# Attention back half of the fused ViT tower kernel: waits around the output transposes, the shared PSUM bank and the normalised output buffer

A Trainium2 kernel in raw Bass, reviewed for correctness before it was run.

## The reference

~~~python
import numpy as np
import jax
import jax.numpy as jnp
def _softmax(x, axis=-1):
    return jax.nn.softmax(x, axis=axis)
def _gelu(x):
    return jax.nn.gelu(x, approximate=True)
def _silu(x):
    return jax.nn.silu(x)
def _sigmoid(x):
    return jax.nn.sigmoid(x)
def _layernorm(x, axis=-1, eps=1e-05):
    m = jnp.mean(x, axis=axis, keepdims=True)
    v = jnp.var(x, axis=axis, keepdims=True)
    return (x - m) / jnp.sqrt(v + eps)
def _scatter_add(tgt, idx, src, axis=0):
    return tgt.at[idx].add(src)
def _segment_sum(src, seg, n):
    return jax.ops.segment_sum(src, seg, n)
kernel_name = 'mk_vit_tower_d1_tok_img768_r4_f00210'
def setup_inputs(seed: int=0):
    np.random.seed(seed)
    _w = jnp.asarray
    def _rec_inputs():
        import jax
        import jax.numpy as jnp
        _rk = jax.random.key(seed)
        x = -0.000596345 + 1.00056 * jax.random.normal(jax.random.fold_in(_rk, 1), (16, 3, 64, 64), jnp.float32)
        return x
    x = _rec_inputs()
    def _L0_tok_setup():
        import jax, jax.numpy as jnp
        import numpy as np
        B = 16
        IMG = 64
        CH = 3
        EMBED = 64
        GP = 16
        PRE = [1, 2, 4]
        N_LEVELS = 3
        FUSED = EMBED * N_LEVELS
        def hilbert_flat_indices(n):
            t = np.arange(n * n, dtype=np.int64)
            x = np.zeros(n * n, dtype=np.int64)
            y = np.zeros(n * n, dtype=np.int64)
            s = 1
            while s < n:
                rx = 1 & t // 2
                ry = 1 & (t ^ rx)
                swap = ry == 0
                flip = swap & (rx == 1)
                x = np.where(flip, s - 1 - x, x)
                y = np.where(flip, s - 1 - y, y)
                x2 = np.where(swap, y, x)
                y2 = np.where(swap, x, y)
                x, y = (x2, y2)
                x = x + s * rx
                y = y + s * ry
                t = t // 4
                s *= 2
            return y * n + x
        def _level(x, idx, W, b, p, gp):
            Bsz, C, H, _ = x.shape
            h = H // p
            t = x.reshape(Bsz, C, h, p, h, p).transpose(0, 2, 4, 3, 5, 1).reshape(Bsz, h * h, p * p * C)
            t = t[:, idx]
            t = t.reshape(Bsz, h * h // gp, gp * p * p * C)
            return t @ W.T + b
        def _interp_linear(x, n_out):
            L = x.shape[1]
            pos = (jnp.arange(n_out, dtype=jnp.float32) + 0.5) * (L / n_out) - 0.5
            pos = jnp.clip(pos, 0.0, L - 1)
            i0 = jnp.floor(pos).astype(jnp.int32)
            i1 = jnp.minimum(i0 + 1, L - 1)
            w = (pos - i0).astype(x.dtype)
            return x[:, i0] * (1.0 - w)[None, :, None] + x[:, i1] * w[None, :, None]
        key = jax.random.key(seed)
        ks = jax.random.split(key, 9)
        inp = {'x': jax.random.normal(ks[0], (B, CH, IMG, IMG), jnp.float32)}
        for i, p in enumerate(PRE):
            din = CH * p * p * GP
            inp[f'W{i}'] = jax.random.normal(ks[1 + 2 * i], (EMBED, din), jnp.float32) * din ** (-0.5)
            inp[f'b{i}'] = jax.random.normal(ks[2 + 2 * i], (EMBED,), jnp.float32) * 0.02
        inp['Wf'] = jax.random.normal(ks[7], (FUSED, FUSED), jnp.float32) * FUSED ** (-0.5)
        inp['bf'] = jax.random.normal(ks[8], (FUSED,), jnp.float32) * 0.02
        for i, p in enumerate(PRE):
            inp[f'idx{i}'] = jnp.asarray(hilbert_flat_indices(IMG // p), jnp.int32)
        return inp
    _L0_tok_all = _L0_tok_setup()
    _L0_tok_in = {k: v for k, v in _L0_tok_all.items() if k in ('W0', 'b0', 'W1', 'b1', 'W2', 'b2', 'Wf', 'bf', 'idx0', 'idx1', 'idx2')}
    del _L0_tok_all
    def _L0_attn_setup():
        import jax, jax.numpy as jnp
        import numpy as np
        B, S, D, H = (8, 256, 192, 12)
        HS = D // H
        key = jax.random.key(seed)
        k1, k2, k3 = jax.random.split(key, 3)
        x = jax.random.normal(k1, (B, S, D), dtype=jnp.float32)
        W_attn = jax.random.normal(k2, (D, 3 * H * HS), dtype=jnp.float32) * 0.02
        b_attn = jnp.zeros((3 * H * HS,), dtype=jnp.float32)
        W_proj = jax.random.normal(k3, (H * HS, D), dtype=jnp.float32) * 0.02
        b_proj = jnp.zeros((D,), dtype=jnp.float32)
        return {'x': x, 'W_attn': W_attn, 'b_attn': b_attn, 'W_proj': W_proj, 'b_proj': b_proj}
    _L0_attn_all = _L0_attn_setup()
    _L0_attn_in = {k: v for k, v in _L0_attn_all.items() if k in ('W_attn', 'b_attn', 'W_proj', 'b_proj')}
    del _L0_attn_all
    def _L0_ffn_setup():
        import jax, jax.numpy as jnp
        import numpy as np
        DEPTH = 11
        def _fff_forward(inputs, weights_in, weights_out, depth=DEPTH):
            B, S, _ = inputs.shape
            n_nodes = weights_in.shape[0]
            max_index = n_nodes - 1
            all_logits = jnp.einsum('bsd,nd->bsn', inputs, weights_in)
            def step(prev_idx, _):
                sel = jnp.clip(prev_idx, 0, max_index)
                logits = jnp.take_along_axis(all_logits, sel[..., None], axis=-1)[..., 0]
                new_idx = jnp.clip(2 * sel + 1 + (logits > 0).astype(sel.dtype), 0, max_index)
                return (new_idx, (logits, new_idx))
            idx0 = jnp.zeros((B, S), dtype=jnp.int32)
            _, (logits_seq, idx_seq) = jax.lax.scan(step, idx0, None, length=depth - 1)
            logits = jnp.concatenate([jnp.zeros((1, B, S), all_logits.dtype), logits_seq], axis=0)
            node_idx = jnp.concatenate([idx0[None], idx_seq], axis=0)
            act = jax.nn.gelu(logits, approximate=False)
            onehot = jax.nn.one_hot(node_idx, n_nodes, dtype=act.dtype)
            coeff = jnp.einsum('dbs,dbsn->bsn', act, onehot)
            return jnp.einsum('bsn,nd->bsd', coeff, weights_out)
        key = jax.random.key(seed)
        k1, k2, k3 = jax.random.split(key, 3)
        B, S, D = (4, 1024, 192)
        n_nodes = 2 * DEPTH - 1
        return {'inputs': jax.random.normal(k1, (B, S, D), dtype=jnp.float32), 'weights_in': jax.random.normal(k2, (n_nodes, D), dtype=jnp.float32), 'weights_out': jax.random.normal(k3, (n_nodes, D), dtype=jnp.float32)}
    _L0_ffn_all = _L0_ffn_setup()
    _L0_ffn_in = {k: v for k, v in _L0_ffn_all.items() if k in ('weights_in', 'weights_out')}
    del _L0_ffn_all
    return {'x': x, 'L0_tok_W0': _L0_tok_in['W0'], 'L0_tok_b0': _L0_tok_in['b0'], 'L0_tok_W1': _L0_tok_in['W1'], 'L0_tok_b1': _L0_tok_in['b1'], 'L0_tok_W2': _L0_tok_in['W2'], 'L0_tok_b2': _L0_tok_in['b2'], 'L0_tok_Wf': _L0_tok_in['Wf'], 'L0_tok_bf': _L0_tok_in['bf'], 'L0_tok_idx0': _L0_tok_in['idx0'], 'L0_tok_idx1': _L0_tok_in['idx1'], 'L0_tok_idx2': _L0_tok_in['idx2'], 'L0_attn_W_attn': _L0_attn_in['W_attn'], 'L0_attn_b_attn': _L0_attn_in['b_attn'], 'L0_attn_W_proj': _L0_attn_in['W_proj'], 'L0_attn_b_proj': _L0_attn_in['b_proj'], 'L0_ffn_weights_in': _L0_ffn_in['weights_in'], 'L0_ffn_weights_out': _L0_ffn_in['weights_out']}
def reference(x, L0_tok_W0, L0_tok_b0, L0_tok_W1, L0_tok_b1, L0_tok_W2, L0_tok_b2, L0_tok_Wf, L0_tok_bf, L0_tok_idx0, L0_tok_idx1, L0_tok_idx2, L0_attn_W_attn, L0_attn_b_attn, L0_attn_W_proj, L0_attn_b_proj, L0_ffn_weights_in, L0_ffn_weights_out):
    import jax
    import jax.numpy as jnp
    def _L0_tok_ref(x, W0, b0, W1, b1, W2, b2, Wf, bf, idx0, idx1, idx2):
        import jax, jax.numpy as jnp
        import numpy as np
        B = 16
        IMG = 64
        CH = 3
        EMBED = 64
        GP = 16
        PRE = [1, 2, 4]
        N_LEVELS = 3
        FUSED = EMBED * N_LEVELS
        def hilbert_flat_indices(n):
            t = np.arange(n * n, dtype=np.int64)
            x = np.zeros(n * n, dtype=np.int64)
            y = np.zeros(n * n, dtype=np.int64)
            s = 1
            while s < n:
                rx = 1 & t // 2
                ry = 1 & (t ^ rx)
                swap = ry == 0
                flip = swap & (rx == 1)
                x = np.where(flip, s - 1 - x, x)
                y = np.where(flip, s - 1 - y, y)
                x2 = np.where(swap, y, x)
                y2 = np.where(swap, x, y)
                x, y = (x2, y2)
                x = x + s * rx
                y = y + s * ry
                t = t // 4
                s *= 2
            return y * n + x
        def _level(x, idx, W, b, p, gp):
            Bsz, C, H, _ = x.shape
            h = H // p
            t = x.reshape(Bsz, C, h, p, h, p).transpose(0, 2, 4, 3, 5, 1).reshape(Bsz, h * h, p * p * C)
            t = t[:, idx]
            t = t.reshape(Bsz, h * h // gp, gp * p * p * C)
            return t @ W.T + b
        def _interp_linear(x, n_out):
            L = x.shape[1]
            pos = (jnp.arange(n_out, dtype=jnp.float32) + 0.5) * (L / n_out) - 0.5
            pos = jnp.clip(pos, 0.0, L - 1)
            i0 = jnp.floor(pos).astype(jnp.int32)
            i1 = jnp.minimum(i0 + 1, L - 1)
            w = (pos - i0).astype(x.dtype)
            return x[:, i0] * (1.0 - w)[None, :, None] + x[:, i1] * w[None, :, None]
        Ws = [(idx0, W0, b0, PRE[0]), (idx1, W1, b1, PRE[1]), (idx2, W2, b2, PRE[2])]
        outs = [_level(x, idx, W, b, p, GP) for idx, W, b, p in Ws]
        n_tokens = outs[0].shape[1]
        outs = [outs[0]] + [_interp_linear(o, n_tokens) for o in outs[1:]]
        y = jnp.concatenate(outs, axis=-1)
        return y @ Wf.T + bf
    def _L0_attn_ref(x, W_attn, b_attn, W_proj, b_proj):
        import jax, jax.numpy as jnp
        import numpy as np
        B, S, D, H = (8, 256, 192, 12)
        HS = D // H
        b, s, d = x.shape
        qkv = (x @ W_attn + b_attn).reshape(b, s, 3, H, HS)
        q, k, v = (qkv[:, :, 0], qkv[:, :, 1], qkv[:, :, 2])
        scale = jnp.sqrt(jnp.asarray(HS, dtype=x.dtype))
        scores = jnp.einsum('bqhd,bkhd->bhqk', q, k) / scale
        causal = jnp.tril(jnp.ones((s, s), dtype=bool))
        scores = jnp.where(causal, scores, -jnp.inf)
        attn = jax.nn.softmax(scores, axis=-1)
        out = jnp.einsum('bhqk,bkhd->bqhd', attn, v).reshape(b, s, H * HS)
        return out @ W_proj + b_proj
    def _L0_ffn_ref(inputs, weights_in, weights_out):
        import jax, jax.numpy as jnp
        import numpy as np
        DEPTH = 11
        def _fff_forward(inputs, weights_in, weights_out, depth=DEPTH):
            B, S, _ = inputs.shape
            n_nodes = weights_in.shape[0]
            max_index = n_nodes - 1
            all_logits = jnp.einsum('bsd,nd->bsn', inputs, weights_in)
            def step(prev_idx, _):
                sel = jnp.clip(prev_idx, 0, max_index)
                logits = jnp.take_along_axis(all_logits, sel[..., None], axis=-1)[..., 0]
                new_idx = jnp.clip(2 * sel + 1 + (logits > 0).astype(sel.dtype), 0, max_index)
                return (new_idx, (logits, new_idx))
            idx0 = jnp.zeros((B, S), dtype=jnp.int32)
            _, (logits_seq, idx_seq) = jax.lax.scan(step, idx0, None, length=depth - 1)
            logits = jnp.concatenate([jnp.zeros((1, B, S), all_logits.dtype), logits_seq], axis=0)
            node_idx = jnp.concatenate([idx0[None], idx_seq], axis=0)
            act = jax.nn.gelu(logits, approximate=False)
            onehot = jax.nn.one_hot(node_idx, n_nodes, dtype=act.dtype)
            coeff = jnp.einsum('dbs,dbsn->bsn', act, onehot)
            return jnp.einsum('bsn,nd->bsd', coeff, weights_out)
        return _fff_forward(inputs, weights_in, weights_out)
    h = _L0_tok_ref(x, L0_tok_W0, L0_tok_b0, L0_tok_W1, L0_tok_b1, L0_tok_W2, L0_tok_b2, L0_tok_Wf, L0_tok_bf, L0_tok_idx0, L0_tok_idx1, L0_tok_idx2)
    h = h + _L0_attn_ref(_layernorm(h, axis=-1), L0_attn_W_attn, L0_attn_b_attn, L0_attn_W_proj, L0_attn_b_proj)
    h = h + _L0_ffn_ref(_layernorm(h, axis=-1), L0_ffn_weights_in, L0_ffn_weights_out)
    return h
_drawn_inputs = setup_inputs
def setup_inputs(seed=0):
    import zlib
    import numpy as np
    out = dict(_drawn_inputs(seed))
    spreads = {'L0_attn_b_attn': (0.0, 0.1), 'L0_attn_b_proj': (0.0, 0.1)}
    factors = {}
    for name, (base, spread) in spreads.items():
        noise = np.random.default_rng([zlib.crc32(name.encode()), seed]).standard_normal(out[name].shape)
        drawn = base * np.exp(spread * noise) if base else spread * noise
        out[name] = jnp.asarray(drawn.astype(out[name].dtype))
    for name, factor in factors.items():
        out[name] = (out[name] * factor).astype(out[name].dtype)
    return out
~~~

## The kernel before

This version passed the check below.

Parts that the change does not touch are left out, as marked.

~~~python
import concourse.bass as bass
from concourse import mybir
from contextlib import ExitStack
B, CH, IMG = 16, 3, 64
GP, EMB = 16, 64
D = 3 * EMB
S = IMG * IMG // GP
P = 128
TT = S // P
NT = B * TT
H, HS = 12, 16
HALF = D // 2
F0, F1, F2 = CH, 4 * CH, 16 * CH
T1, T2 = S // 4, S // 16
NODES = 21
NCO = 32
EPS = 1e-5
PARTS = 3
KQ = 6 * HS
NM = 2 * H
SU = 9
SCALE = 0.25
class Image:
    def __init__(self, pair, off):
        self.pair, self.off = pair, off
        number = off if isinstance(pair, int) else None
        self.first, self.second, self.last = number == 0, number == 1, number == B - 1
    def __add__(self, n):
        return Image(self.pair, self.off + n)
# ... lines 30 to 33 left out
def vit_tower_kernel(nc, x0, x1, x2, ix0, ix1, ix2, w0, w1t, w2t, wft, bcol, bf,
# ... lines 35 to 37 left out
    ALU = mybir.AluOpType
    ACT = mybir.ActivationFunctionType
    AX = mybir.AxisListType
    ctx = ExitStack()
    with ctx:
        def sb(name, shape, dt=fp32):
            return ctx.enter_context(nc.sbuf_tensor(name, shape, dt))
        def sem(name):
            return ctx.enter_context(nc.semaphore(name))
        ID = sb("ID", [P, P])
        IDB = sb("IDB", [P, P], bf16)
        MASKQ = sb("MASKQ", [P, 4, P], bf16)
        MASKK = sb("MASKK", [P, 4, P], bf16)
        SEL = sb("SEL", [NM, H, P], bf16)
# ... lines 52 to 54 left out
        WFS = sb("WFS", [EMB, 3, D])
        WA = sb("WA", [HALF, 2, 3 * D])
        WP = sb("WP", [HALF, 2, D])
        WIN = sb("WIN", [HALF, 2, NODES])
        WEX = sb("WEX", [NCO, D])
        BC = sb("BC", [EMB, 3])
        BFB = sb("BFB", [P, D])
        BQK = sb("BQK", [HALF, 4])
        BV = sb("BV", [P, D])
        BP = sb("BP", [P, D])
# ... lines 65 to 67 left out
        CB = sb("CB", [P, D])
        C0 = sb("C0", [GP * F0, D])
        HT = sb("HT", [P, NT, D])
        ST = sb("ST", [P, NT, 6])
        MV = sb("MV", [P, NT, 2])
        VE = sb("VE", [P, NT])
        SD = sb("SD", [P, NT])
        RSTD = sb("RSTD", [P, NT])
        NMR = sb("NMR", [P, NT])
        XN = sb("XN", [P, TT, D])
        XNT = sb("XNT", [HALF, 2, S])
        PART = [sb(f"PART{i}", [HALF, 4, S], bf16) for i in range(PARTS)]
        RES = sb("RES", [HALF, 4, S])
        VA = [sb(f"VA{i}", [P, TT, H, 32]) for i in range(2)]
        MX = sb("MX", [P, TT, H])
        MP = sb("MP", [P, TT, 2, H], bf16)
        MT = sb("MT", [NM, S], bf16)
        OT = sb("OT", [P, 3, S])
        RC = sb("RC", [P, TT, H])
        ON = sb("ON", [P, TT, D])
        ONT = sb("ONT", [HALF, 2, S])
# ... lines 89 to 91 left out
        CO = sb("CO", [P, NT, NCO])
        with ExitStack() as early:
            tok = lambda name, shape, dt=fp32: early.enter_context(nc.sbuf_tensor(name, shape, dt))
# ... lines 95 to 104 left out
            LH = tok("LH", [P, NT, P])
            RH = tok("RH", [P, B, D])
        QS = [sb(f"QS{i}", [KQ, H, S], bf16) for i in range(2)]
        KS = [sb(f"KS{i}", [KQ, H, S], bf16) for i in range(2)]
        PT = sb("PT", [P, SU, 512])
        X2 = sb("X2", [P, 4, D])
        X2T = [sb(f"X2T{i}", [HALF, 2, P]) for i in range(4)]
        LG = sb("LG", [P, NT, NODES])
        GE = sb("GE", [P, NT, NODES])
        SG = sb("SG", [P, NT, NODES])
        NS = sb("NS", [P, NT, NODES])
        RE = sb("RE", [P, NT, 22])
        QQ = sb("QQ", [P, NT, 10])
        COT = [sb(f"COT{i}", [NCO, P]) for i in range(4)]
        OUTS = sb("OUTS", [P, 4, 2 * D])
        BANK = [ctx.enter_context(nc.psum_tensor(f"bank{i}", [P, 512], fp32)) for i in range(8)]
# ... lines 121 to 134 left out
        st_ps, exp_ok, av_ps, ot_ok = sem("st_ps"), sem("exp_ok"), sem("av_ps"), sem("ot_ok")
        t1_ps, rc_ok, on_ok, t2_ps, ont_ok, pj_ps, h2_ok = [
            sem(n) for n in ("t1_ps", "rc_ok", "on_ok", "t2_ps", "ont_ok", "pj_ps", "h2_ok")]
        st2_ok, mv2_ok, mvh_ok = sem("st2_ok"), sem("mv2_ok"), sem("mvh_ok")
        x2_ok, x2t_ps, x2t_ok, lg_ps, lg_ok, ge_ok, tree = [
# ... lines 140 to 143 left out
        N_CONST = 18
        S_BANK = [0, 1]
        T_BANK = [2, 3]
        O_BANK = [4, 5]
        MA, MB = 6, 7
# ... lines 149 to 228 left out
        def _(act):
# ... lines 230 to 261 left out
            def first_part(b, w):
                act.wait_ge(qk_ps, b.count(2, w + 1))
                if w == 0 and not b.first:
                    act.wait_ge(stored, b.count(16 * PARTS))
                for m in range(2):
# ... lines 267 to 269 left out
            def outputs_t(b):
                act.wait_ge(t2_ps, b.count(1, 1))
                nc.scalar.copy(ONT[:, :, :], BANK[MA][0:HALF, :].rearrange("p (k s) -> p k s", k=2)).then_inc(ont_ok, 1)
            def out_group(b, late):
# ... lines 274 to 279 left out
            def step(b, par, has_front, has_back):
# ... lines 281 to 290 left out
                for v in range(SU):
                    act.wait_ge(st_ps, b.count(SU, v + 1))
                    if has_back and v % 3 == 0:
                        act.wait_ge(av_ps, (b - 1).count(3, v // 3 + 1))
                    nc.scalar.activation(PT[:, v, :], BANK[T_BANK[(SU * par + v) % 2]][:, :], ACT.Exp, scale=SCALE).then_inc(exp_ok, 1)
# ... lines 296 to 298 left out
            front(Image(0, 0))
            first_part(Image(0, 0), 0)
            first_part(Image(0, 0), 1)
            step(Image(0, 0), 0, True, False)
            with act.Fori(0, (B - 2) // 2) as i:
                step(Image(i, 1), 1, True, True)
                step(Image(i, 2), 0, True, True)
            step(Image(0, B - 1), 1, False, True)
            out_group(Image(0, B - 1), True)
            outputs_t(Image(0, B - 1))
            act.wait_ge(var_ok, 2)
            nc.scalar.activation(SD[:, :], VE[:, :], ACT.Sqrt).then_inc(sd_ok, 1)
            for k in range(NT):
                act.wait_ge(x2t_ps, k + 1)
                if k >= 4:
                    act.wait_ge(lg_ps, k - 3)
                nc.scalar.copy(X2T[k % 4][:, :, :], BANK[k % 2][0:HALF, 0:2 * P].rearrange("p (k s) -> p k s", k=2)).then_inc(x2t_ok, 1)
            act.wait_ge(lg_ok, NT // 8)
            nc.scalar.activation(GE[:, :, :], LG[:, :, :], ACT.Gelu).then_inc(ge_ok, 1)
            for k in range(NT):
                act.wait_ge(cot_ps, k + 1)
                if k >= 4:
                    act.wait_ge(o_ps, (k - 4) // 2 + 1)
                nc.scalar.copy(COT[k % 4][:, :], BANK[k % 2][0:NCO, 0:P]).then_inc(cot_ok, 1)
        @block.vector
        def _(dve):
            dve.wait_ge(ld_const, 16 * N_CONST)
            job = 0
            def d_bank():
                return BANK[4 + job % 4]
            dve.wait_ge(g1_in, 16 * (GP // 2))
            nc.vector.tensor_copy(G1R[:, :, :].rearrange("p b (g f) -> p g b f", f=F1), G1[:, :, :].rearrange("p g (b f) -> p g b f", f=F1)).then_inc(g1r_ok, 1)
            for q in range(4):
                dve.wait_ge(pe_d, job + 1)
                nc.vector.tensor_copy(G1T[:, :, 4 * q:4 * q + 4, :],
                                      d_bank()[0:HALF, :].rearrange("p (b g t) -> p g b t", b=4, g=2)).then_inc(dve_d, 1)
                job += 1
            dve.wait_ge(pe_d, job + 1)
            nc.vector.tensor_tensor(CB[:, :], d_bank()[:, 0:D], BFB[:, :], ALU.add).then_inc(dve_d, 1)
            job += 1
            dve.wait_ge(pe_d, job + 1)
            nc.vector.tensor_copy(C0[:, :], d_bank()[0:GP * F0, 0:D]).then_inc(dve_d, 1)
            job += 1
            dve.wait_ge(dve_d, 6)
            for q in range(B // 2):
                dve.wait_ge(pe_d, job + 1)
                nc.vector.tensor_tensor(RH[T1:P, 2 * q:2 * q + 2, :], d_bank()[T1:P, 0:2 * D].rearrange("p (b d) -> p b d", b=2),
                                        CB[T1:P, :].rearrange("p (a d) -> p a d", a=1).broadcast_to([T1, 2, D]), ALU.add).then_inc(dve_d, 1)
                job += 1
            done = 0
            for t in range(TT):
                dve.wait_ge(g0_in[t], 16 * GP)
                nc.vector.tensor_copy(G0R[:, t, :, :].rearrange("p b (g f) -> p g b f", f=F0),
                                      G0[:, t, :, :].rearrange("p g (b f) -> p g b f", f=F0)).then_inc(g0r_ok, 1)
                for q in range(B // 2):
                    dve.wait_ge(pe_d, job + 1)
                    view = HT[:, :, :].rearrange("p (b t) d -> p b t d", t=TT)[:, 2 * q:2 * q + 2, t, :]
                    nc.vector.tensor_copy(view, d_bank()[:, 0:2 * D].rearrange("p (b d) -> p b d", b=2)).then_inc(dve_d, 1)
                    job += 1
                    dve.wait_ge(dve_d, job)
                    for b in (2 * q, 2 * q + 1):
                        nc.vector.bn_stats(ST[:, TT * b + t, :], HT[:, TT * b + t, :]).then_inc(stat, 1)
                        done += 1
            dve.wait_ge(stat, NT)
            for k in range(NT):
                nc.vector.bn_aggr(MV[:, k, :], ST[:, k, :]).then_inc(stat, 1)
            def rstd(round_):
                nc.vector.tensor_scalar(VE[:, :], MV[:, :, 1], EPS, None, ALU.add).then_inc(var_ok, 1)
                dve.wait_ge(sd_ok, round_)
                nc.vector.reciprocal(RSTD[:, :], SD[:, :]).then_inc(rstd_ok, 1)
                dve.wait_ge(rstd_ok, round_)
                nc.vector.scalar_tensor_tensor(NMR[:, :], MV[:, :, 0], -1.0, RSTD[:, :], ALU.mult, ALU.mult).then_inc(nmr_ok, 1)
            dve.wait_ge(stat, 2 * NT)
            rstd(1)
            dve.wait_ge(va_init, 4)
            def norm(b):
                if not b.first:
                    dve.wait_ge(xt_ps, b.count(1))
                for t in range(TT):
                    k = b.count(TT, t)
                    ins = nc.vector.tensor_scalar(XN[:, t, :], HT[:, bass.ds(k, 1), :].rearrange("p a d -> p (a d)"),
                                                  RSTD[:, bass.ds(k, 1)], NMR[:, bass.ds(k, 1)], ALU.mult, ALU.add)
                ins.then_inc(xn_ok, 1)
            def row_max(b, par, u):
                dve.wait_ge(s_ps, b.count(SU, u + 1))
                if u == 0 and not b.first:
                    dve.wait_ge(mp_ok, b.count(1))
                bank = BANK[S_BANK[(SU * par + u) % 2]]
                if u < 3:
                    nc.vector.reduce_max(MX[:, 0, 4 * u:4 * u + 4], bank[:, :].rearrange("p (h k) -> p h k", h=4), AX.X).then_inc(max_ok, 1)
                else:
                    nc.vector.reduce_max(MX[:, 1, 2 * (u - 3):2 * (u - 3) + 2], bank[:, :].rearrange("p (h k) -> p h k", h=2), AX.X).then_inc(max_ok, 1)
            def rest(b, w):
                dve.wait_ge(p0_ok, b.count(2, w + 1))
                if w == 0 and not b.first:
                    dve.wait_ge(p2_ok, b.count(1))
                for m in range(2):
                    ins = nc.vector.scalar_tensor_tensor(RES[:, 2 * w + m, :], BANK[MB][0:HALF, m * S:(m + 1) * S],
                                                         BQK[:, 2 * w + m:2 * w + m + 1], PART[0][:, 2 * w + m, :], ALU.add, ALU.subtract)
                ins.then_inc(r_ok, 1)
            def middle(b):
                dve.wait_ge(r_ok, b.count(2, 2))
                nc.vector.tensor_copy(PART[1][:, :, :], RES[:, :, :]).then_inc(p1_ok, 1)
            def values(b, par):
                dve.wait_ge(v_ps, b.count(1, 1))
                if not (b.first or b.second):
                    dve.wait_ge(av_ps, (b - 1).count(3))
                for t in range(TT):
                    ins = nc.vector.tensor_tensor(VA[par][:, t, :, 0:HS], BANK[MB][:, t * D:(t + 1) * D].rearrange("p (h d) -> p h d", h=H),
                                                  BV[:, :].rearrange("p (h d) -> p h d", h=H), ALU.add)
                ins.then_inc(v_ok, 1)
            def normalise(b, t):
                dve.wait_ge(t1_ps, b.count(2, t + 1))
                o = BANK[MA][:, 0:3 * P].rearrange("p (h c) -> p h c", h=H)
                nc.vector.reciprocal(RC[:, t, :], o[:, :, HS]).then_inc(rc_ok, 1)
                if t == 0 and not b.first:
                    dve.wait_ge(t2_ps, b.count(1))
                dve.wait_ge(rc_ok, b.count(2, t + 1))
                nc.vector.tensor_tensor(ON[:, t, :].rearrange("p (h c) -> p h c", h=H), o[:, :, 0:HS],
                                        RC[:, t, :].rearrange("p (h a) -> p h a", a=1).broadcast_to([P, H, HS]), ALU.mult).then_inc(on_ok, 1)
            def minus_max(b):
                dve.wait_ge(max_ok, b.count(SU, SU))
                if not b.first:
                    dve.wait_ge(mt_ps, b.count(1))
                nc.vector.tensor_scalar(MP[:, :, 0, :], MX[:, :, :], -1.0, None, ALU.mult).then_inc(mh_ok, 1)
                dve.wait_ge(mh_ok, b.count(1, 1))
                nc.vector.scalar_tensor_tensor(MP[:, :, 1, :], MX[:, :, :], -1.0, MP[:, :, 0, :], ALU.mult, ALU.subtract).then_inc(mp_ok, 1)
            def residual(b):
                dve.wait_ge(pj_ps, b.count(1, 1))
                hv = HT[:, bass.ds(b.count(TT), TT), :]
                nc.vector.tensor_tensor(H2[:, :, :], BANK[MA][:, 0:2 * D].rearrange("p (t d) -> p t d", t=2), hv, ALU.add).then_inc(h2_ok, 1)
                dve.wait_ge(h2_ok, b.count(2, 1))
                nc.vector.tensor_tensor(H2[:, :, :], H2[:, :, :], BP[:, :].rearrange("p (a d) -> p a d", a=1).broadcast_to([P, 2, D]),
                                        ALU.add).then_inc(h2_ok, 1)
                dve.wait_ge(h2_ok, b.count(2, 2))
                for t in range(TT):
                    nc.vector.bn_stats(ST2[:, t, :], H2[:, t, :]).then_inc(st2_ok, 1)
                dve.wait_ge(st2_ok, b.count(2, 2))
                nc.vector.tensor_scalar(hv, H2[:, :, :], 1.0, None, ALU.mult)
                for t in range(TT):
                    nc.vector.bn_aggr(MV2[:, t, :], ST2[:, t, :]).then_inc(mv2_ok, 1)
                dve.wait_ge(mv2_ok, b.count(2, 2))
                nc.vector.tensor_scalar(MV[:, bass.ds(b.count(TT), TT), :], MV2[:, :, :], 1.0, None, ALU.mult).then_inc(mvh_ok, 1)
            def step(b, par, has_front, has_back):
                if has_front:
                    norm(b + 1)
                row_max(b, par, 0)
                row_max(b, par, 1)
                row_max(b, par, 2)
                if has_back:
                    normalise(b - 1, 0)
                row_max(b, par, 3)
                if has_front:
                    rest(b + 1, 0)
                row_max(b, par, 4)
                if has_back:
                    normalise(b - 1, 1)
                row_max(b, par, 5)
                if has_front:
                    rest(b + 1, 1)
                    middle(b + 1)
                row_max(b, par, 6)
                row_max(b, par, 7)
                row_max(b, par, 8)
                minus_max(b)
                if has_front:
                    values(b + 1, 1 - par)
                if has_back:
                    residual(b - 1)
            dve.wait_ge(nmr_ok, 1)
            norm(Image(0, 0))
            rest(Image(0, 0), 0)
            rest(Image(0, 0), 1)
            middle(Image(0, 0))
            values(Image(0, 0), 0)
            step(Image(0, 0), 0, True, False)
            with dve.Fori(0, (B - 2) // 2) as i:
                step(Image(i, 1), 1, True, True)
                step(Image(i, 2), 0, True, True)
            step(Image(0, B - 1), 1, False, True)
            normalise(Image(0, B - 1), 0)
            normalise(Image(0, B - 1), 1)
            residual(Image(0, B - 1))
            dve.wait_ge(mvh_ok, B)
            rstd(2)
            dve.wait_ge(nmr_ok, 2)
            for k in range(NT):
                if k >= 4:
                    dve.wait_ge(x2t_ps, k - 3)
                nc.vector.tensor_scalar(X2[:, k % 4, :], HT[:, k, :], RSTD[:, k:k + 1], NMR[:, k:k + 1], ALU.mult, ALU.add).then_inc(x2_ok, 1)
                if k % 8 == 7 and k > 8:
                    g = k // 8 - 1
                    dve.wait_ge(lg_ps, 8 * (g + 1))
                    nc.vector.tensor_copy(LG[:, 8 * g:8 * g + 8, :], BANK[4 + g % 2][:, 0:8 * NODES].rearrange("p (t n) -> p t n", t=8)).then_inc(lg_ok, 1)
            g = NT // 8 - 1
            dve.wait_ge(lg_ps, NT)
            nc.vector.tensor_copy(LG[:, 8 * g:8 * g + 8, :], BANK[4 + g % 2][:, 0:8 * NODES].rearrange("p (t n) -> p t n", t=8)).then_inc(lg_ok, 1)
            links = [0]
            def link(ins):
                links[0] += 1
                ins.then_inc(tree, 1)
                dve.wait_ge(tree, links[0])
            dve.wait_ge(lg_ok, NT // 8)
            nc.vector.tensor_scalar(SG[:, :, :], LG[:, :, :], 0.0, None, ALU.is_gt).then_inc(tree, 1)
            nc.vector.tensor_scalar(NS[:, :, :], LG[:, :, :], 0.0, None, ALU.is_le).then_inc(tree, 1)
            links[0] += 2
            link(nc.vector.memset(RE[:, :, 0:1], 1.0))
            for lo, hi in ((0, 1), (1, 3), (3, 7), (7, 10)):
                kids = RE[:, :, 2 * lo + 1:2 * hi + 1].rearrange("p t (n c) -> p t n c", c=2)
                nc.vector.tensor_tensor(kids[:, :, :, 0], RE[:, :, lo:hi], NS[:, :, lo:hi], ALU.mult).then_inc(tree, 1)
                links[0] += 1
                link(nc.vector.tensor_tensor(kids[:, :, :, 1], RE[:, :, lo:hi], SG[:, :, lo:hi], ALU.mult))
            link(nc.vector.reduce_sum(RE[:, :, 21:22].rearrange("p t a -> p (t a)"), RE[:, :, 15:20], AX.X))
            link(nc.vector.tensor_scalar(RE[:, :, 20:21], RE[:, :, 21:22], -1.0, 6.0, ALU.mult, ALU.add))
            dve.wait_ge(ge_ok, 1)
            nc.vector.tensor_tensor(CO[:, :, 21:32], RE[:, :, 10:21], GE[:, :, 10:21], ALU.mult).then_inc(tree, 1)
            links[0] += 1
            link(nc.vector.tensor_tensor(QQ[:, :, :], RE[:, :, 0:10], GE[:, :, 0:10], ALU.mult))
            kids = CO[:, :, 1:21].rearrange("p t (n c) -> p t n c", c=2)
            nc.vector.tensor_tensor(kids[:, :, :, 0], QQ[:, :, :], NS[:, :, 0:10], ALU.mult).then_inc(co_ok, 1)
            nc.vector.tensor_tensor(kids[:, :, :, 1], QQ[:, :, :], SG[:, :, 0:10], ALU.mult).then_inc(co_ok, 1)
            for k in range(NT // 2):
                dve.wait_ge(o_ps, k + 1)
                if k >= 4:
                    dve.wait_ge(out_ok[k // 2 % 2], 16 * (k // 4))
                nc.vector.tensor_tensor(OUTS[:, k % 4, :], BANK[4 + k % 2][:, 0:2 * D], HT[:, 2 * k:2 * k + 2, :].rearrange("p t d -> p (t d)"),
                                        ALU.add).then_inc(o_ok, 1)
        @block.tensor
        def _(pe):
            pe.wait_ge(ld_const, 16 * N_CONST)
            ja, jd = 0, 0
            def a_bank():
# ... lines 531 to 587 left out
                    bank = a_bank()
                    for j in range(4):
                        b = 4 * q + j
                        ins = nc.tensor.transpose(bank[0:GP * F0, j * P:(j + 1) * P], G0R[:, t, b, :], ID[:, :])
                    ins.then_inc(pe_a, 1)
                    ja += 1
                if t == 0:
                    pe.wait_ge(ld_z2, 16 * B)
                    pe.wait_ge(ld_interp, 16)
                    pe.wait_ge(dve_d, 14)
                for q in range(B // 2):
                    bank = d_bank()
                    pe.wait_ge(act_a, 21 + 4 * t + q // 2 + 1)
                    for j in range(2):
                        b = 2 * q + j
                        ins = nc.tensor.matmul(bank[:, j * D:(j + 1) * D], LH[:, TT * b + t, :], RH[:, b, :], start=True, stop=True)
                    ins.then_inc(pe_d, 1)
                    jd += 1
            pe.wait_ge(act_a, 29)
            pe.wait_ge(dve_d, 30)
            def xn_t(b):
                pe.wait_ge(xn_ok, b.count(1, 1))
                if not (b.first or b.second):
                    pe.wait_ge(mt_ok, (b - 1).count(1))
                for k in range(2):
                    for t in range(TT):
                        ins = nc.tensor.transpose(BANK[MB][0:HALF, k * S + t * P:k * S + (t + 1) * P], XN[:, t, k * HALF:(k + 1) * HALF], ID[:, :])
                ins.then_inc(xt_ps, 1)
            def qk(b, w):
                pe.wait_ge(xnt_ok, b.count(1, 1))
                if w == 1:
                    pe.wait_ge(r_ok, b.count(2, 1))
                for m in range(2):
                    for k in range(2):
                        ins = nc.tensor.matmul(BANK[MB][0:HALF, m * S:(m + 1) * S], WA[:, k, (2 * w + m) * HALF:(2 * w + m + 1) * HALF],
                                               XNT[:, k, :], start=k == 0, stop=k == 1)
                ins.then_inc(qk_ps, 1)
            def v_proj(b):
                pe.wait_ge(r_ok, b.count(2, 2))
                for t in range(TT):
                    for k in range(2):
                        ins = nc.tensor.matmul(BANK[MB][:, t * D:(t + 1) * D], XNT[:, k, t * P:(t + 1) * P], WA[:, k, 2 * D:3 * D],
                                               start=k == 0, stop=k == 1)
                ins.then_inc(v_ps, 1)
            def scores(b, par, u):
                n = SU * par + u
                if b.first:
                    if u >= 2:
                        pe.wait_ge(max_ok, u - 1)
                else:
                    pe.wait_ge(max_ok, b.count(SU, u - 1))
                bank = BANK[S_BANK[n % 2]]
                if u < 3:
                    for j in range(4):
                        h = 4 * u + j
                        nc.tensor.matmul(bank[:, j * P:(j + 1) * P], QS[par][:, h, 0:P], KS[par][:, h, 0:P], start=j == 0, stop=False)
                    nc.tensor.matmul(bank[:, :], IDB[:, :], MASKQ[:, :, :].rearrange("p a k -> p (a k)"), start=False, stop=True).then_inc(s_ps, 1)
                else:
                    for j in range(2):
                        h = 2 * (u - 3) + j
                        nc.tensor.matmul(bank[:, j * S:(j + 1) * S], QS[par][:, h, P:S], KS[par][:, h, :], start=j == 0, stop=False)
                    nc.tensor.matmul(bank[:, :].rearrange("p (h k) -> p h k", h=2)[:, :, P:S], IDB[:, :], MASKQ[:, 0:2, :],
                                     start=False, stop=True).then_inc(s_ps, 1)
            def max_t(b):
                pe.wait_ge(mp_ok, b.count(1, 1))
                if not b.last:
                    pe.wait_ge(v_ok, b.count(1, 2))
                for t in range(TT):
                    ins = nc.tensor.transpose(BANK[MB][0:NM, t * P // 2:(t + 1) * P // 2].bitcast(bf16), MP[:, t, :, :].rearrange("p a h -> p (a h)"), IDB[:, :])
                ins.then_inc(mt_ps, 1)
            def scores_t(b, par, v):
                n = SU * par + v
                if b.first:
                    if v >= 2:
                        pe.wait_ge(exp_ok, v - 1)
                else:
                    pe.wait_ge(exp_ok, b.count(SU, v - 1))
                bank = BANK[T_BANK[n % 2]]
                g, r = v // 3, v % 3
                if r < 2:
                    hs = [4 * g + 2 * r, 4 * g + 2 * r + 1]
                    for j, h in enumerate(hs):
                        nc.tensor.matmul(bank[:, j * S:(j + 1) * S], KS[par][:, h, 0:P], QS[par][:, h, :], start=j == 0, stop=False)
                    for j, h in enumerate(hs):
                        nc.tensor.matmul(bank[:, j * S:(j + 1) * S], SEL[:, h, :], MT[:, :], start=False, stop=False)
                    nc.tensor.matmul(bank[:, :].rearrange("p (h k) -> p h k", h=2)[:, :, 0:P], IDB[:, :], MASKK[:, 0:2, :],
                                     start=False, stop=True).then_inc(st_ps, 1)
                else:
                    for j in range(4):
                        h = 4 * g + j
                        nc.tensor.matmul(bank[:, j * P:(j + 1) * P], KS[par][:, h, P:S], QS[par][:, h, P:S], start=j == 0, stop=False)
                    for j in range(4):
                        nc.tensor.matmul(bank[:, j * P:(j + 1) * P], SEL[:, 4 * g + j, :], MT[:, P:S], start=False, stop=False)
                    nc.tensor.matmul(bank[:, :], IDB[:, :], MASKK[:, :, :].rearrange("p a k -> p (a k)"), start=False, stop=True).then_inc(st_ps, 1)
            def weighted(b, par, g):
                pe.wait_ge(exp_ok, b.count(SU, 3 * g + 3))
                if g == 0 and not b.first:
                    pe.wait_ge(ot_ok, (b - 1).count(2, 1))
                if g == 2 and not b.first:
                    pe.wait_ge(ot_ok, b.count(2))
                if g == 0:
                    pe.wait_ge(v_ok, b.count(1, 1))
                bank = BANK[O_BANK[g // 2]]
                c = (g % 2) * S
                for j in range(4):
                    nc.tensor.matmul(bank[32 * j:32 * j + 32, c:c + S], VA[par][:, 0, 4 * g + j, :],
                                     PT[:, 3 * g + j // 2, (j % 2) * S:(j % 2 + 1) * S], start=True, stop=False, skip_group_check=True)
                for j in range(4):
                    ins = nc.tensor.matmul(bank[32 * j:32 * j + 32, c + P:c + S], VA[par][:, 1, 4 * g + j, :],
                                           PT[:, 3 * g + 2, j * P:(j + 1) * P], start=False, stop=True, skip_group_check=True)
                ins.then_inc(av_ps, 1)
            def out_t(b, t):
                pe.wait_ge(ot_ok, b.count(2, 2))
                if t == 1:
                    pe.wait_ge(on_ok, b.count(2, 1))
                elif not b.first:
                    pe.wait_ge(h2_ok, b.count(2))
                for g in range(3):
                    ins = nc.tensor.transpose(BANK[MA][:, g * P:(g + 1) * P], OT[:, g, t * P:(t + 1) * P], ID[:, :])
                ins.then_inc(t1_ps, 1)
            def on_t(b):
                pe.wait_ge(on_ok, b.count(2, 2))
                for k in range(2):
                    for t in range(TT):
                        ins = nc.tensor.transpose(BANK[MA][0:HALF, k * S + t * P:k * S + (t + 1) * P], ON[:, t, k * HALF:(k + 1) * HALF], ID[:, :])
                ins.then_inc(t2_ps, 1)
            def project(b):
                pe.wait_ge(ont_ok, b.count(1, 1))
                for t in range(TT):
                    for k in range(2):
                        ins = nc.tensor.matmul(BANK[MA][:, t * D:(t + 1) * D], ONT[:, k, t * P:(t + 1) * P], WP[:, k, :], start=k == 0, stop=k == 1)
                ins.then_inc(pj_ps, 1)
            def step(b, par, has_front, has_back):
                pe.wait_ge(stacked, (b + 1).count(12 * 16))
                scores(b, par, 0)
                if has_back:
                    weighted(b - 1, 1 - par, 2)
                scores(b, par, 1)
                if has_front:
                    xn_t(b + 1)
                scores(b, par, 2)
                if has_back:
                    out_t(b - 1, 0)
                scores(b, par, 3)
                if has_front:
                    qk(b + 1, 0)
                scores(b, par, 4)
                if has_back:
                    out_t(b - 1, 1)
                scores(b, par, 5)
                if has_front:
                    qk(b + 1, 1)
                scores(b, par, 6)
                if has_back:
                    on_t(b - 1)
                scores(b, par, 7)
                scores(b, par, 8)
                if has_front:
                    v_proj(b + 1)
                if has_back:
                    project(b - 1)
                max_t(b)
                pe.wait_ge(mt_ok, b.count(1, 1))
                for v in range(6):
                    scores_t(b, par, v)
                weighted(b, par, 0)
                for v in range(6, 9):
                    scores_t(b, par, v)
                weighted(b, par, 1)
            xn_t(Image(0, 0))
            qk(Image(0, 0), 0)
            qk(Image(0, 0), 1)
            v_proj(Image(0, 0))
            pe.wait_ge(v_ok, 1)
            step(Image(0, 0), 0, True, False)
            with pe.Fori(0, (B - 2) // 2) as i:
                step(Image(i, 1), 1, True, True)
                step(Image(i, 2), 0, True, True)
            step(Image(0, B - 1), 1, False, True)
            last = Image(0, B - 1)
            weighted(last, 1, 2)
            out_t(last, 0)
            out_t(last, 1)
            on_t(last)
            project(last)
            def logits(k):
                pe.wait_ge(x2t_ok, k + 1)
                if k % 8 == 0 and k >= 16:
                    pe.wait_ge(lg_ok, k // 8 - 1)
                for c in range(2):
                    ins = nc.tensor.matmul(BANK[4 + (k // 8) % 2][:, (k % 8) * NODES:(k % 8 + 1) * NODES], X2T[k % 4][:, c, :], WIN[:, c, :],
                                           start=c == 0, stop=c == 1)
                ins.then_inc(lg_ps, 1)
            for k in range(NT):
                pe.wait_ge(x2_ok, k + 1)
                if k >= 2:
                    pe.wait_ge(x2t_ok, k - 1)
                for c in range(2):
                    ins = nc.tensor.transpose(BANK[k % 2][0:HALF, c * P:(c + 1) * P], X2[:, k % 4, c * HALF:(c + 1) * HALF], ID[:, :])
                ins.then_inc(x2t_ps, 1)
                if k >= 1:
                    logits(k - 1)
            logits(NT - 1)
            def output(k):
                pe.wait_ge(cot_ok, k + 1)
                if k % 2 == 0 and k >= 4:
                    pe.wait_ge(o_ok, k // 2 - 1)
                ins = nc.tensor.matmul(BANK[4 + (k // 2) % 2][:, (k % 2) * D:(k % 2 + 1) * D], COT[k % 4][:, :], WEX[:, :], start=True, stop=True)
                if k % 2:
                    ins.then_inc(o_ps, 1)
            pe.wait_ge(co_ok, 2)
            pe.wait_ge(lg_ok, NT // 8)
            pe.wait_ge(va_init, 5)
            for k in range(NT):
                if k >= 2:
                    pe.wait_ge(cot_ok, k - 1)
                nc.tensor.transpose(BANK[k % 2][0:NCO, 0:P], CO[:, k, :], ID[:, :]).then_inc(cot_ps, 1)
                if k >= 1:
                    output(k - 1)
            output(NT - 1)
def _interp(length):
    import numpy as np
    pos = np.clip((np.arange(S, dtype=np.float32) + np.float32(0.5)) * np.float32(length / S) - np.float32(0.5), 0, length - 1)
    lo = np.floor(pos).astype(np.int32)
    hi = np.minimum(lo + 1, length - 1)
    w = (pos - lo).astype(np.float32)
    m = np.zeros((length, S), np.float32)
    np.add.at(m, (lo, np.arange(S)), np.float32(1) - w)
    np.add.at(m, (hi, np.arange(S)), w)
    return m
def kernel(x, L0_tok_W0, L0_tok_b0, L0_tok_W1, L0_tok_b1, L0_tok_W2, L0_tok_b2, L0_tok_Wf, L0_tok_bf,
           L0_tok_idx0, L0_tok_idx1, L0_tok_idx2, L0_attn_W_attn, L0_attn_b_attn, L0_attn_W_proj, L0_attn_b_proj,
# ... lines 820 to 858 left out
    args = [nc.dram_tensor(n, a.shape, mybir.dt.from_np(a.dtype), kind="ExternalInput").ap() for n, a in arrays.items()]
    out = nc.dram_tensor("out", (B * S, D), mybir.dt.float32, kind="ExternalOutput").ap()
    parts = nc.dram_tensor("parts", (B, PARTS, 4, HALF, S), mybir.dt.bfloat16, kind="Internal").ap()
# ... lines 862 to 865 left out
~~~

## The change

The kernel pipelines sixteen images over hand-synchronised engines, so that image b's scores run while image b-1 is normalised, projected and added to the residual. This version trims the synchronisation of that back half. `normalise` no longer waits on `t2_ps` before it rewrites `ON`, and `out_t` no longer waits on `h2_ok` before it rewrites `BANK[MA]`. The remaining semaphore chains (`t1_ps`, `ont_ok`, `max_ok`) are meant to carry these orderings, which saves one wait per image on the vector queue and one on the tensor queue.

~~~diff
--- before.py
+++ after.py
@@ -410,10 +410,8 @@
             def normalise(b, t):
                 dve.wait_ge(t1_ps, b.count(2, t + 1))
                 o = BANK[MA][:, 0:3 * P].rearrange("p (h c) -> p h c", h=H)
                 nc.vector.reciprocal(RC[:, t, :], o[:, :, HS]).then_inc(rc_ok, 1)
-                if t == 0 and not b.first:
-                    dve.wait_ge(t2_ps, b.count(1))
                 dve.wait_ge(rc_ok, b.count(2, t + 1))
                 nc.vector.tensor_tensor(ON[:, t, :].rearrange("p (h c) -> p h c", h=H), o[:, :, 0:HS],
                                         RC[:, t, :].rearrange("p (h a) -> p h a", a=1).broadcast_to([P, H, HS]), ALU.mult).then_inc(on_ok, 1)
             def minus_max(b):
@@ -699,10 +697,8 @@
             def out_t(b, t):
                 pe.wait_ge(ot_ok, b.count(2, 2))
                 if t == 1:
                     pe.wait_ge(on_ok, b.count(2, 1))
-                elif not b.first:
-                    pe.wait_ge(h2_ok, b.count(2))
                 for g in range(3):
                     ins = nc.tensor.transpose(BANK[MA][:, g * P:(g + 1) * P], OT[:, g, t * P:(t + 1) * P], ID[:, :])
                 ins.then_inc(t1_ps, 1)
             def on_t(b):
~~~

## The check

The check is the build for the chip, then a run in the instruction-level simulator with its race detector on. The run must end, and the outputs must be finite and agree with the reference within bounds. The ways it can end:

A. it passes
B. a data race: two accesses to the same memory (SBUF, PSUM or DRAM) that nothing orders, a PSUM bank conflict among them
C. a semaphore race: a wait that different increments can meet, or an increment or clear that is not ordered with a wait and can change what the wait sees
D. deadlock or hang: instructions wait on each other for ever, whether the build finds the cycle, the simulator stops, or the run times out
E. NaN or inf turns up in an output or on the way
F. wrong values: finite, but they differ from the reference by more than the check allows
G. a read of memory that was never written or still holds another tile's data, or an access out of bounds
H. the build refuses the kernel: no space, an operand or instruction that the hardware rules do not allow, or a check of the builder such as low-precision accumulation
I. the chip stops the program with an error

## The review, before the run

`b.count(n, m)` is read as n·b + m. Each deleted wait guarded the reuse of a buffer, so each needs another chain in the first step, the loop and the drain.

**`ON`, formerly guarded by `t2_ps`.**
- `on_t(b-1)` reads `ON` on the PE, and `normalise(b, 0)` overwrites `ON[:, 0, :]` on the DVE.
- `normalise(b, 0)` still waits for `t1_ps` ≥ 2b+1, which only `out_t(b, 0)` supplies.
- On the PE, `out_t(b, 0)` follows `project(b-1)`, which waits for `ont_ok` ≥ b.
- ACT posts `ont_ok` in `outputs_t(b-1)`, after `act.wait_ge(t2_ps, b.count(1, 1))`.
- The chain is therefore on_t, `t2_ps`, `ont_ok`, project, out_t, `t1_ps`, normalise. It also holds for image 15, where `out_t(last, 0)` comes after `project(14)`. Safe.

**`BANK[MA]`, formerly guarded by `h2_ok`.** `residual(b-1)` reads `BANK[MA][:, 0:2 * D]` on the DVE, and `out_t(b, 0)` writes columns 0 to 383 of the same bank on the PE. These are exactly the same 384 columns.

*Loop trips.*
- `out_t(b, 0)` runs inside PE `step(b+1)`, after `scores(b+1, par, 2)`.
- That call waits for `max_ok` ≥ 9(b+1)+1, so `row_max(b+1, 0)` has finished.
- On the DVE that row_max comes after `residual(b-1)`, which closes `step(b)` and itself waits for `h2_ok` ≥ 2b.
- The deleted wait was implied here. This covers images 1 to 14; image 0 never had it.

*Drain.*
- Image 15 has no following step. `out_t(last, 0)` is called directly after `step(Image(0, B - 1), 1, False, True)` and `weighted(last, 1, 2)`, so no `scores(16, ...)` supplies the `max_ok` edge.
- The matching reader is `residual(14)`, the last thing in DVE `step(15)`, after `minus_max(15)`.
- After `project(14)` the PE waits on `mp_ok` ≥ 16, posted before `residual(14)`.
- It then waits on `mt_ok`, on `exp_ok`, on `ot_ok` ≥ 30 in `weighted(last, 1, 2)`, and on `ot_ok` ≥ 32 in `out_t`.
- `v_ok` in `max_t` is skipped for the last image, and the `v_ok` count in `weighted(15, ..., 0)` was met a step earlier.
- The visible ACT waits behind `exp_ok` are `st_ps` and `av_ps`, both PE events. `ot_ok` comes from the `out_group` copies, whose body is not shown but has no evident need of `h2_ok`.
- Nothing visible makes the PE observe `h2_ok` ≥ 29, the completion of that read. The deleted wait asked for 30.

So `residual(14)`'s first `tensor_tensor` and `out_t(15, 0)`'s transposes are an unordered DVE read and PE write of one bank, on the same bytes. In time, nine `scores_t` units with their exps separate them, so the numbers would probably be right. A detector that works from ordering should still report the pair. The Trainium skill's PSUM page says such accesses must be semaphore-guarded by bank and quadrant, because the hardware does not arbitrate.

**Other checks.**
- `out_t(15, 1)` waits for `on_ok` ≥ 31, from `normalise(15, 0)`, which follows `residual(14)` on the DVE. Ordered.
- `on_t(15)` and `project(15)` come after `on_ok` ≥ 32 and `ont_ok` ≥ 16. Ordered.
- Only waits were removed. Increment counts on `t1_ps`, `t2_ps`, `h2_ok` and `on_ok` are unchanged, so no new deadlock arises.
- Shapes, dtypes, allocation and arithmetic are untouched.

The place that deserves least trust is `out_t(last, 0)` in the PE epilogue against `residual(14)`. The remaining doubt is an ordering edge hidden in the omitted ACT lines.

A 10%, B 85%, C 1%, D 1%, E 0.5%, F 1.5%, G 0.5%, H 0.5%, I 0%

Forecast: B

## The result

The version failed with a data race.

~~~text
PsumBankConflict: PSUM bank conflict (core 0): PE WRITE(bank6) and the earlier DVE READ(bank6) both use PSUM bank 6, partitions 0-31, and nothing orders them: the earlier instruction is DVE instruction #593 and engine PE is only synchronized with DVE instructions through #592. Two engines may not access one 2048-byte PSUM bank within the same 32-partition quadrant at the same time, reads included and whether or not their bytes overlap (here partitions 0-127 on DVE and 0-127 on PE): the bank is one single-ported RAM per partition and the hardware does not arbitrate. On trn2 the NEFF runs to completion and NRT reports TRAINIUM_NC_ERROR_TYPE_PSUM_COLLISION (NRT_EXEC_COMPLETED_WITH_ERR, code 1004), a colliding read can return corrupted data and a colliding Activation or DVE write is mostly dropped; measured for every pairing of a PE write, an Activation read or write and a DVE read or write in one block, clean across quadrants and across banks. Order the two with a semaphore wait, or put them on different banks. (neuron-cc's scheduler fences such pairs, in a pass concourse does not run; Tile serializes the accesses to each PSUM bank.)
Prior Instruction I-1424 : DVE TensorTensor wait:S[pj_ps]>=15 out=[dt.float32@H2_set:[[384, 128], [1, 384]]] in=[dt.float32@bank6_set:[[512, 128], [1, 384]], dt.float32@HT_set+5376:[[6144, 128], [1, 384]]] op=AluOpType.add  update:S[h2_ok]++1
Current Instruction I-2631 :  PE Matmult wait:S[ot_ok]>=32 out=[dt.float32@bank6_set:[[512, 128], [1, 128]]] in=[dt.float32@ID_set:[[128, 128], [1, 128]], dt.float32@OT_set:[[768, 128], [1, 128]]] start_tensor_calc=True stop_tensor_calc=True is_transpose=True tile_size=(128, 128) tile_position=(0, 0) 
~~~

## The repair

A later version passed the same check. Against the failing version:

~~~diff
--- before.py
+++ after.py
@@ -692,18 +692,20 @@
                                      PT[:, 3 * g + j // 2, (j % 2) * S:(j % 2 + 1) * S], start=True, stop=False, skip_group_check=True)
                 for j in range(4):
                     ins = nc.tensor.matmul(bank[32 * j:32 * j + 32, c + P:c + S], VA[par][:, 1, 4 * g + j, :],
                                            PT[:, 3 * g + 2, j * P:(j + 1) * P], start=False, stop=True, skip_group_check=True)
                 ins.then_inc(av_ps, 1)
             def out_t(b, t):
                 pe.wait_ge(ot_ok, b.count(2, 2))
                 if t == 1:
                     pe.wait_ge(on_ok, b.count(2, 1))
+                elif b.last:
+                    pe.wait_ge(h2_ok, b.count(2))
                 for g in range(3):
                     ins = nc.tensor.transpose(BANK[MA][:, g * P:(g + 1) * P], OT[:, g, t * P:(t + 1) * P], ID[:, :])
                 ins.then_inc(t1_ps, 1)
             def on_t(b):
                 pe.wait_ge(on_ok, b.count(2, 2))
                 for k in range(2):
                     for t in range(TT):
                         ins = nc.tensor.transpose(BANK[MA][0:HALF, k * S + t * P:k * S + (t + 1) * P], ON[:, t, k * HALF:(k + 1) * HALF], ID[:, :])
                 ins.then_inc(t2_ps, 1)
~~~

## Why

**The fault.** The change deleted `pe.wait_ge(h2_ok, b.count(2))` from `out_t`. For image 15 nothing else kept the PE from rewriting `BANK[MA]` before the DVE had finished reading it for image 14.

**Which accesses the tool names.**
- The earlier instruction is the first `tensor_tensor` of `residual(14)`. It waits for `pj_ps`>=15, which is `b.count(1, 1)` at b = 14. It reads 384 elements of HT from offset 5376 = 28·192, where the first tile of image 14 starts, and 384 columns of bank 6.
- The later instruction is the first transpose of `out_t(last, 0)`. It waits for `ot_ok`>=32, which is `b.count(2, 2)` at b = 15. Its OT operand has no offset, so t = 0 and g = 0, and it writes bank 6.

**Order of events.**
- In DVE code order, `step(Image(0, B - 1), 1, False, True)` runs `minus_max(15)` and then `residual(14)`; there is no `values` call between them.
- On the PE, `project(14)` starts the pair by posting `pj_ps` = 15. `max_t(15)` then waits for `mp_ok`>=16, posted by the last instruction of `minus_max(15)`.
- No later PE wait before `out_t(last, 0)` learns of a newer DVE instruction. They are on `mt_ok`, `exp_ok`, `ot_ok`, and a `v_ok` count already reached in the previous step.
- The tool says the PE is synchronised with the DVE only through #592, and the reader is #593. This fits `mp_ok` being the last edge, since the `minus_max(15)` instruction directly precedes the reader in DVE code. That #592 is that instruction is an inference, because the numbering is not listed.

**Why the loop trips are ordered.** `out_t(b, 0)` there runs in `step(b+1)`, after `scores(b+1, par, 2)`. That call waits for `max_ok` ≥ 9(b+1)+1, and the DVE reaches `row_max(b+1, 0)` only after `residual(b-1)`. Image 15 has no following step, so it lacks this edge.

**The repair.** It adds
`elif b.last:`
`pe.wait_ge(h2_ok, b.count(2))`.

`last` is true only when `pair` is an int and the offset is B - 1, so the wait is emitted for the drain call alone. Its value is 30. `residual(14)` raises `h2_ok` to 29 when the bank read completes and to 30 after the add of `BP`. The PE therefore cannot write the bank until the read has retired.

This is a real ordering and not a silencing of the check. It adds no deadlock: the one wait in `residual(14)` on another engine is `pj_ps`>=15, and the DVE work before `residual(14)` is already awaited through `mp_ok`>=16; both precede the new wait in PE order. A wait for 29 would also cover the bank read (not run).

**What is unrelated.** The other deleted wait, on `t2_ps` in `normalise`, stays deleted in the passing version. It was redundant through `ont_ok`, `project` and `t1_ps`. The `h2_ok` wait for images 1 to 14 also stays deleted, and the passing run agrees with the `max_ok` argument.

**Not settled.** The evidence does not show how far apart the two accesses fell in simulated time, nor whether the output values would have been right.

## On a chip

It could do harm, depending on timing: the Trainium skill's PSUM page says that a PE write and a DVE read in one bank and quadrant at the same time raise a collision error, and that the colliding read mostly returns wrong data. A `residual(14)` delayed past the transposes would, by the code, also read transposed `OT` in place of the projection. No run on a chip and no timing of the two accesses is shown.

## The review in hindsight

The forecast was right, and the tool named the pair that the review trusted least. The deciding step was to treat the drain apart from the loop: "Image 15 has no following step", so no `scores(16, ...)` supplies the `max_ok` edge. The review then listed the semaphores that the PE waits on later and found that `mp_ok` ≥ 16 is posted before `residual(14)`. That agrees with the tool's report that the PE knows DVE instructions only through #592, with the reader at #593.

Its closing of the `t2_ps` deletion and of images 1 to 14 was also borne out, since the repaired version leaves both without their old waits and passes.

One remark lacked support: "so the numbers would probably be right". The nine `scores_t` units do stand between the `mp_ok` wait and `out_t(last, 0)` in PE order, but no timing was worked out from them and no run settles it. The forecast did not rest on it.

## What to carry to other kernels

When a wait is deleted because another semaphore chain implies it, trace that chain again for the prologue and for the drain. In a software pipeline the implied edge often comes from the next step's work, and the last item has no next step. For each remaining wait, find the newest instruction of the other engine that it proves finished, and compare it with the instruction that touches the buffer. For PSUM, make that comparison per bank and quadrant.
